# Third-pass start on the tensor engine and the softmax scratch output in the raw-Bass GNN kernel

A Trainium2 kernel in raw Bass, reviewed for correctness before it was run.

## The reference

~~~python
import numpy as np
import jax
import jax.numpy as jnp
def _softmax(x, axis=-1):
    return jax.nn.softmax(x, axis=axis)
def _gelu(x):
    return jax.nn.gelu(x, approximate=True)
def _silu(x):
    return jax.nn.silu(x)
def _sigmoid(x):
    return jax.nn.sigmoid(x)
def _layernorm(x, axis=-1, eps=1e-05):
    m = jnp.mean(x, axis=axis, keepdims=True)
    v = jnp.var(x, axis=axis, keepdims=True)
    return (x - m) / jnp.sqrt(v + eps)
def _scatter_add(tgt, idx, src, axis=0):
    return tgt.at[idx].add(src)
def _segment_sum(src, seg, n):
    return jax.ops.segment_sum(src, seg, n)
kernel_name = 'mk_gnn_preln_d2_gnn_r8_b52c8a'
def setup_inputs(seed: int=0):
    np.random.seed(seed)
    _w = jnp.asarray
    def _rec_inputs():
        import jax
        import jax.numpy as jnp
        _gk = jax.random.key(seed)
        x = -0.0003713 + 1 * jax.random.normal(jax.random.fold_in(_gk, 1), (6250, 128), jnp.float32)
        _s = jax.random.randint(jax.random.fold_in(_gk, 2), (50000,), 0, 6250, jnp.int32)
        _d = jax.random.randint(jax.random.fold_in(_gk, 3), (50000,), 0, 6250, jnp.int32)
        _loop = jnp.arange(6250, dtype=jnp.int32)
        src = jnp.concatenate([_s, _d, _loop])
        dst = jnp.concatenate([_d, _s, _loop])
        _o = jnp.argsort(dst, stable=True)
        src = src[_o]
        dst = dst[_o]
        edge_attr_128 = -4.0964e-05 + 1.00013 * jax.random.normal(jax.random.fold_in(_gk, 11), (106250, 128), jnp.float32)
        edge_weight = jax.random.uniform(jax.random.fold_in(_gk, 13), (106250,), jnp.float32, 0.0, 0.999999)
        return (x, src, dst, edge_attr_128, edge_weight)
    x, src, dst, edge_attr_128, edge_weight = _rec_inputs()
    def _L0_gnn_setup():
        import jax, jax.numpy as jnp
        import numpy as np
        N, E = (12500, 80000)
        D_IN, D_EDGE, D_OUT = (128, 128, 128)
        key = jax.random.key(seed)
        ks = jax.random.split(key, 7)
        x = jax.random.normal(ks[0], (N, D_IN), jnp.float32)
        src = jax.random.randint(ks[1], (E,), 0, N, dtype=jnp.int32)
        dst = jax.random.randint(ks[2], (E,), 0, N, dtype=jnp.int32)
        edge_index = jnp.stack([src, dst], axis=0)
        edge_weight = jax.random.uniform(ks[3], (E,), jnp.float32)
        edge_attr = jax.random.normal(ks[4], (E, D_EDGE), jnp.float32)
        W_msg = jax.random.normal(ks[5], (2 * D_IN + D_EDGE, D_OUT), jnp.float32) / jnp.sqrt(2.0 * D_IN + D_EDGE)
        W_self = jax.random.normal(ks[6], (D_IN, D_OUT), jnp.float32) / jnp.sqrt(float(D_IN))
        return {'x': x, 'edge_index': edge_index, 'edge_weight': edge_weight, 'edge_attr': edge_attr, 'W_msg': W_msg, 'W_self': W_self}
    _L0_gnn_all = _L0_gnn_setup()
    _L0_gnn_in = {k: v for k, v in _L0_gnn_all.items() if k in ('W_msg', 'W_self')}
    del _L0_gnn_all
    def _L1_gnn_setup():
        import jax, jax.numpy as jnp
        import numpy as np
        N = 6250
        E = 200000
        D_IN = 128
        D_HID = 128
        def _sage_conv(x, src, dst, W_l, b_l, W_r, num_nodes):
            msgs = x[src]
            agg = jax.ops.segment_sum(msgs, dst, num_segments=num_nodes)
            cnt = jax.ops.segment_sum(jnp.ones((src.shape[0],), x.dtype), dst, num_segments=num_nodes)
            mean = agg / jnp.maximum(cnt, 1.0)[:, None]
            return mean @ W_l.T + b_l + x @ W_r.T
        key = jax.random.key(seed)
        k_x, k_e, k1, k2, k3, k4 = jax.random.split(key, 6)
        x = jax.random.normal(k_x, (N, D_IN), dtype=jnp.float32)
        edge_index = jax.random.randint(k_e, (2, E), 0, N, dtype=jnp.int32)
        s1 = 1.0 / np.sqrt(D_IN)
        s2 = 1.0 / np.sqrt(D_HID)
        W1_l = jax.random.uniform(k1, (D_HID, D_IN), jnp.float32, -s1, s1)
        b1_l = jnp.zeros((D_HID,), jnp.float32)
        W1_r = jax.random.uniform(k2, (D_HID, D_IN), jnp.float32, -s1, s1)
        W2_l = jax.random.uniform(k3, (D_HID, D_HID), jnp.float32, -s2, s2)
        b2_l = jnp.zeros((D_HID,), jnp.float32)
        W2_r = jax.random.uniform(k4, (D_HID, D_HID), jnp.float32, -s2, s2)
        return {'x': x, 'edge_index': edge_index, 'W1_l': W1_l, 'b1_l': b1_l, 'W1_r': W1_r, 'W2_l': W2_l, 'b2_l': b2_l, 'W2_r': W2_r}
    _L1_gnn_all = _L1_gnn_setup()
    _L1_gnn_in = {k: v for k, v in _L1_gnn_all.items() if k in ('W1_l', 'b1_l', 'W1_r', 'W2_l', 'b2_l', 'W2_r')}
    del _L1_gnn_all
    return {'x': x, 'src': src, 'dst': dst, 'edge_attr_128': edge_attr_128, 'edge_weight': edge_weight, 'L0_gnn_W_msg': _L0_gnn_in['W_msg'], 'L0_gnn_W_self': _L0_gnn_in['W_self'], 'L1_gnn_W1_l': _L1_gnn_in['W1_l'], 'L1_gnn_b1_l': _L1_gnn_in['b1_l'], 'L1_gnn_W1_r': _L1_gnn_in['W1_r'], 'L1_gnn_W2_l': _L1_gnn_in['W2_l'], 'L1_gnn_b2_l': _L1_gnn_in['b2_l'], 'L1_gnn_W2_r': _L1_gnn_in['W2_r']}
def reference(x, src, dst, edge_attr_128, edge_weight, L0_gnn_W_msg, L0_gnn_W_self, L1_gnn_W1_l, L1_gnn_b1_l, L1_gnn_W1_r, L1_gnn_W2_l, L1_gnn_b2_l, L1_gnn_W2_r):
    import jax
    import jax.numpy as jnp
    def _L0_gnn_ref(x, edge_index, edge_weight, edge_attr, W_msg, W_self):
        import jax, jax.numpy as jnp
        import numpy as np
        N, E = (12500, 80000)
        D_IN, D_EDGE, D_OUT = (128, 128, 128)
        src, dst = (edge_index[0], edge_index[1])
        d = x.shape[1]
        W_i, W_j, W_e = (W_msg[:d], W_msg[d:2 * d], W_msg[2 * d:])
        h_i = x @ W_i
        h_j = x @ W_j
        msg = h_i[dst] + h_j[src] + edge_attr @ W_e
        msg = edge_weight[:, None] * msg
        agg = jax.ops.segment_sum(msg, dst, num_segments=x.shape[0])
        return agg + x @ W_self
    def _L1_gnn_ref(x, edge_index, W1_l, b1_l, W1_r, W2_l, b2_l, W2_r):
        import jax, jax.numpy as jnp
        import numpy as np
        N = 6250
        E = 200000
        D_IN = 128
        D_HID = 128
        def _sage_conv(x, src, dst, W_l, b_l, W_r, num_nodes):
            msgs = x[src]
            agg = jax.ops.segment_sum(msgs, dst, num_segments=num_nodes)
            cnt = jax.ops.segment_sum(jnp.ones((src.shape[0],), x.dtype), dst, num_segments=num_nodes)
            mean = agg / jnp.maximum(cnt, 1.0)[:, None]
            return mean @ W_l.T + b_l + x @ W_r.T
        src, dst = (edge_index[0], edge_index[1])
        num_nodes = x.shape[0]
        h = _sage_conv(x, src, dst, W1_l, b1_l, W1_r, num_nodes)
        h = jax.nn.relu(h)
        h = _sage_conv(h, src, dst, W2_l, b2_l, W2_r, num_nodes)
        return jax.nn.log_softmax(h, axis=-1)
    edge_index = jnp.stack([src, dst])
    h = jnp.maximum(_layernorm(x, axis=-1), 0.0)
    x = x + _L0_gnn_ref(h, edge_index, edge_weight, edge_attr_128, L0_gnn_W_msg, L0_gnn_W_self)
    h = jnp.maximum(_layernorm(x, axis=-1), 0.0)
    x = x + _L1_gnn_ref(h, edge_index, L1_gnn_W1_l, L1_gnn_b1_l, L1_gnn_W1_r, L1_gnn_W2_l, L1_gnn_b2_l, L1_gnn_W2_r)
    return x
_drawn_inputs = setup_inputs
def setup_inputs(seed=0):
    import zlib
    import numpy as np
    out = dict(_drawn_inputs(seed))
    spreads = {'L1_gnn_b1_l': (0.0, 0.8), 'L1_gnn_b2_l': (0.0, 0.613)}
    factors = {'L1_gnn_W1_l': 2.858, 'L1_gnn_W2_l': 2.669}
    for name, (base, spread) in spreads.items():
        noise = np.random.default_rng([zlib.crc32(name.encode()), seed]).standard_normal(out[name].shape)
        drawn = base * np.exp(spread * noise) if base else spread * noise
        out[name] = jnp.asarray(drawn.astype(out[name].dtype))
    for name, factor in factors.items():
        out[name] = (out[name] * factor).astype(out[name].dtype)
    return out
~~~

## The kernel before

This version failed with a data race:

~~~text
PsumBankConflict: PSUM bank conflict (core 0): PE WRITE(psB0) and the earlier Activation READ(psB0) both use PSUM bank 3, partitions 0-31, and nothing orders them: the earlier instruction is Activation instruction #143 and engine PE is only synchronized with Activation instructions through #142. Two engines may not access one 2048-byte PSUM bank within the same 32-partition quadrant at the same time, reads included and whether or not their bytes overlap (here partitions 0-127 on Activation and 0-127 on PE): the bank is one single-ported RAM per partition and the hardware does not arbitrate. On trn2 the NEFF runs to completion and NRT reports TRAINIUM_NC_ERROR_TYPE_PSUM_COLLISION (NRT_EXEC_COMPLETED_WITH_ERR, code 1004), a colliding read can return corrupted data and a colliding Activation or DVE write is mostly dropped; measured for every pairing of a PE write, an Activation read or write and a DVE read or write in one block, clean across quadrants and across banks. Order the two with a semaphore wait, or put them on different banks. (neuron-cc's scheduler fences such pairs, in a pass concourse does not run; Tile serializes the accesses to each PSUM bank.)
Prior Instruction I-796 : ACT Activation out=[dt.float32@h_sb_set:R[Activation_tmp_794][[6272, 128], [1, 128]]] in=[dt.float32@psB0_set:[[512, 128], [1, 128]], 0, 1, 0] func=ActivationFunctionType.Relu  update:S[h_ready2]++1
[cut]
~~~

~~~python
from contextlib import ExitStack
import concourse.bass as bass
from concourse import mybir
P = 128
NODES, EDGES, FEATS = 6250, 106250, 128
BLOCKS = -(-NODES // P)
TILES = 13
CHUNK = P * TILES
CHUNKS = -(-EDGES // CHUNK)
ACC = (BLOCKS + 1) * P
EPS = 1e-5
UNROLL = 7
STEPS = BLOCKS // UNROLL
PBANKS = 4
assert STEPS * UNROLL == BLOCKS and CHUNKS % 2 == 0
W_I, W_J, W_E, W_SELF, W1_L, W1_R, W2_L, W2_R = range(8)
def gnn_program(nc, x, src, dst, edge_attr, edge_weight, edge_valid, weights, biases, out):
    f32, i32 = mybir.dt.float32, mybir.dt.int32
    ALU = mybir.AluOpType
    ACT = mybir.ActivationFunctionType
    AX = mybir.AxisListType
    x_v = x.rearrange("(t p) f -> p t f", p=P)
    src_v = src.rearrange("(c p j) -> c p j", p=P, j=TILES)
    dst_v = dst.rearrange("(c p j) -> c p j", p=P, j=TILES)
    attr_v = edge_attr.rearrange("(c p j) f -> c p (j f)", p=P, j=TILES)
    factor_v = [a.rearrange("(c p j) -> c p j", p=P, j=TILES) for a in (edge_weight, edge_valid, edge_valid)]
    table = [nc.dram_tensor(f"h_table{n}", (BLOCKS * P, FEATS), f32, kind="Internal").ap() for n in range(3)]
    table_v = [t.rearrange("(t p) f -> p t f", p=P) for t in table]
    ctx = ExitStack()
    with ctx:
        def sb(name, shape, dt=f32):
            return ctx.enter_context(nc.sbuf_tensor(name, shape, dt))
        def ps(name):
            return ctx.enter_context(nc.psum_tensor(name, [P, 512], f32))
        def sem(name):
            return ctx.enter_context(nc.semaphore(name))
        x_sb = sb("x_sb", [P, BLOCKS, FEATS])
        h_sb = sb("h_sb", [P, BLOCKS, FEATS])
        hT = sb("hT", [P, BLOCKS * P])
        accA = sb("accA", [P, ACC])
        accE = sb("accE", [P, ACC])
        accN = sb("accN", [P, ACC])
        rows = [sb(f"rows{b}", [P, TILES, FEATS]) for b in range(2)]
        attr = [sb(f"attr{b}", [P, TILES, FEATS]) for b in range(2)]
        src_i = [sb(f"src_i{b}", [P, TILES], i32) for b in range(2)]
        dst_i = [sb(f"dst_i{b}", [P, TILES], i32) for b in range(2)]
        factor = [sb(f"factor{b}", [P, TILES]) for b in range(2)]
        dst_rel = [sb(f"dst_rel{b}", [P, TILES]) for b in range(2)]
        onehot = sb("onehot", [P, TILES, P])
        w_sb = sb("w_sb", [P, 8, FEATS])
        bias_row = sb("bias_row", [1, 2, FEATS])
        iota_i = sb("iota_i", [P, P], i32)
        iota_f = sb("iota_f", [P, P])
        ident = sb("ident", [P, P])
        ones = sb("ones", [P, P])
        eps_col = sb("eps_col", [P, 1])
        dst_all = sb("dst_all", [P, CHUNKS, TILES], i32)
        dst_min = sb("dst_min", [P, CHUNKS])
        dst_max = sb("dst_max", [P, CHUNKS])
        span = sb("span", [CHUNKS, 2])
        base_f = sb("base_f", [1, CHUNKS])
        top_f = sb("top_f", [1, CHUNKS])
        base_row = sb("base_row", [1, CHUNKS], i32)
        nwin_row = sb("nwin_row", [1, CHUNKS], i32)
        base_bc = sb("base_bc", [P, CHUNKS])
        stats = sb("stats", [P, BLOCKS, 6])
        meanvar = sb("meanvar", [P, BLOCKS, 2])
        std = sb("std", [P, BLOCKS])
        rstd = sb("rstd", [P, BLOCKS])
        shift = sb("shift", [P, BLOCKS])
        mark = sb("mark", [1, 1])
        pool_turn = sb("pool_turn", [P, 1])
        psA, psE, psN = ps("psA"), ps("psE"), ps("psN")
        psB = [ps(f"psB{n}") for n in range(PBANKS)]
        psS = ps("psS")
        bank = psB + [psA, psE, psN]
        const_in = sem("const_in")
        dst_in = sem("dst_in")
        consts = sem("consts")
        v_self = sem("v_self")
        a_self = sem("a_self")
        span_t = sem("span_t")
        windows = sem("windows")
        acc_zero = [sem(f"acc_zero{p}") for p in range(3)]
        sem_std = [sem(f"std{p}") for p in range(2)]
        sem_var = [sem(f"var{p}") for p in range(2)]
        norm_ready = [sem(f"norm_ready{p}") for p in range(2)]
        h_ready = [sem(f"h_ready{p}") for p in range(3)]
        h_turned = [sem(f"h_turned{p}") for p in range(3)]
        hT_ready = [sem(f"hT_ready{p}") for p in range(3)]
        table_out = [sem(f"table_out{p}") for p in range(3)]
        meta_in = [[sem(f"meta_in{p}{b}") for b in range(2)] for p in range(3)]
        attr_in = [sem(f"attr_in{b}") for b in range(2)]
        rows_in = [[sem(f"rows_in{p}{b}") for b in range(2)] for p in range(3)]
        hot_ready = [sem(f"hot_ready{p}") for p in range(3)]
        win_done = [sem(f"win_done{p}") for p in range(3)]
        chunk_done = [sem(f"chunk_done{p}") for p in range(3)]
        rel_ready = [sem(f"rel_ready{p}") for p in range(3)]
        added = [sem(f"added{p}") for p in range(3)]
        span_v = sem("span_v")
        turns = [sem(f"turns{p}") for p in range(3)]
        stats_ready = [sem(f"stats_ready{p}") for p in range(2)]
        sums_ready = [sem(f"sums_ready{p}") for p in range(3)]
        mixed = [sem(f"mixed{p}") for p in range(3)]
        mix_read = [sem(f"mix_read{p}") for p in range(3)]
        soft_max = sem("soft_max")
        soft_exp = sem("soft_exp")
        soft_ln = sem("soft_ln")
        out_ready = sem("out_ready")
        out_done = sem("out_done")
        block = ctx.enter_context(nc.Block())
        @block.sync
        def _(sp):
            sp.dma_start(dst_all[:, :, :], dst_v.rearrange("c p j -> p c j")).then_inc(dst_in, 16)
            sp.dma_start(x_sb[:, :, :], x_v).then_inc(const_in, 16)
            sp.dma_start(w_sb[:, :, :], weights.rearrange("w k f -> k w f")).then_inc(const_in, 16)
            sp.dma_start(bias_row[:, :, :], biases.rearrange("(a b) f -> a b f", a=1)).then_inc(const_in, 16)
            def load_chunk(p, b, c):
                for to, what in ((src_i, src_v), (dst_i, dst_v), (factor, factor_v[p])):
                    sp.dma_start(to[b][:, :], what[bass.ds(c, 1), :, :].rearrange("a p j -> p (a j)")).then_inc(meta_in[p][b], 16)
                if p == 0:
                    sp.dma_start(attr[b][:, :, :].rearrange("p j f -> p (j f)"),
                                 attr_v[bass.ds(c, 1), :, :].rearrange("a p n -> p (a n)")).then_inc(attr_in[b], 16)
            for p in range(3):
                if p > 0:
                    sp.wait_ge(chunk_done[p - 1], CHUNKS)
                for b in range(2):
                    load_chunk(p, b, b)
                sp.wait_ge(h_ready[p], BLOCKS)
                sp.dma_start(table_v[p], h_sb[:, :, :]).then_inc(table_out[p], 16)
                with sp.Fori(0, CHUNKS // 2 - 1) as i:
                    for b in range(2):
                        sp.wait_ge(chunk_done[p], i * 2 + (b + 1))
                        load_chunk(p, b, i * 2 + (b + 2))
            sp.wait_ge(out_ready, BLOCKS)
            sp.dma_start(out.rearrange("(t p) f -> p t f", p=P), h_sb[:, :, :]).then_inc(out_done, 16)
            sp.wait_ge(out_done, 16)
        @block.gpsimd
        def _(pool):
            pool.iota(iota_i[:, :], pattern=[[1, P]], base=0, channel_multiplier=0).then_inc(consts, 1)
            pool.memset(ones[:, :], 1.0).then_inc(consts, 1)
            pool.memset(eps_col[:, :], EPS).then_inc(consts, 1)
            pool.wait_ge(consts, 3)
            pool.tensor_copy(iota_f[:, :], iota_i[:, :]).then_inc(consts, 1)
            pool.affine_select(out=ident[:, :], in_=ones[:, :], compare_op=ALU.is_equal, fill=0.0,
                               base=0, pattern=[[-1, P]], channel_multiplier=1).then_inc(consts, 1)
            for p in range(3):
                if p > 0:
                    pool.wait_ge(mixed[p - 1], BLOCKS)
                pool.memset(accA[:, :], 0.0).then_inc(acc_zero[p], 1)
                if p == 0:
                    pool.memset(accE[:, :], 0.0).then_inc(acc_zero[p], 1)
                if p < 2:
                    pool.memset(accN[:, :], 0.0).then_inc(acc_zero[p], 1)
                pool.wait_ge(table_out[p], 16)
                if p > 0:
                    pool.wait_ge(turns[p - 1], CHUNKS + 1)
                pool.memset(pool_turn[:, :], 0.0).then_inc(turns[p], 1)
                with pool.Fori(0, CHUNKS // 2) as i:
                    for b in range(2):
                        c = i * 2 + b
                        pool.wait_ge(turns[p], c + 1)
                        pool.wait_ge(meta_in[p][b], i * 48 + 48)
                        pool.tensor_tensor(pool_turn[:, :], eps_col[:, :], eps_col[:, :], ALU.add).then_inc(turns[p], 1)
                        for j in range(TILES):
                            pool.indirect_dma_start(
                                out=rows[b][:, j, :], out_offset=None, in_=table[p][:, :],
                                in_offset=bass.IndirectOffsetOnAxis(ap=src_i[b][:, j:j + 1], axis=0),
                            ).then_inc(rows_in[p][b], 16)
        @block.scalar
        def _(act):
            act.wait_ge(consts, 5)
            for p in range(2):
                act.wait_ge(sem_var[p], BLOCKS)
                nc.scalar.activation(std[:, :], meanvar[:, :, 1], ACT.Sqrt, bias=eps_col[:, 0:1]).then_inc(sem_std[p], 1)
                act.wait_ge(norm_ready[p], 1)
                if p > 0:
                    act.wait_ge(table_out[p - 1], 16)
                with act.Fori(0, STEPS) as i:
                    for k in range(UNROLL):
                        t = i * UNROLL + k
                        nc.scalar.activation(h_sb[:, bass.ds(t, 1), :].rearrange("p a f -> p (a f)"),
                                             x_sb[:, bass.ds(t, 1), :].rearrange("p a f -> p (a f)"), ACT.Relu,
                                             bias=shift[:, bass.ds(t, 1)], scale=rstd[:, bass.ds(t, 1)]).then_inc(h_ready[p], 1)
            act.wait_ge(table_out[1], 16)
            with act.Fori(0, STEPS) as i:
                for k in range(UNROLL):
                    act.wait_ge(mixed[1], i * UNROLL + (k + 1))
                    nc.scalar.activation(h_sb[:, bass.ds(i * UNROLL + k, 1), :].rearrange("p a f -> p (a f)"),
                                         bank[k][:, 0:FEATS], ACT.Relu).then_inc(h_ready[2], 1)
            act.wait_ge(soft_max, 1)
            with act.Fori(0, STEPS) as i:
                for k in range(UNROLL):
                    t = i * UNROLL + k
                    nc.scalar.activation(onehot[:, k, :], h_sb[:, bass.ds(t, 1), :].rearrange("p a f -> p (a f)"), ACT.Exp,
                                         bias=shift[:, bass.ds(t, 1)], accum_out=rstd[:, bass.ds(t, 1)]).then_inc(soft_exp, 1)
            act.wait_ge(soft_exp, BLOCKS)
            nc.scalar.activation(std[:, :], rstd[:, :], ACT.Ln).then_inc(soft_ln, 1)
        @block.tensor
        def _(pe):
            pe.wait_ge(consts, 5)
            pe.wait_ge(span_v, 2)
            nc.tensor.transpose(psS[0:CHUNKS, 0:P], dst_min[:, :], ident[:, :]).then_inc(span_t, 1)
            nc.tensor.transpose(psS[0:CHUNKS, P:2 * P], dst_max[:, :], ident[:, :]).then_inc(span_t, 1)
            pe.wait_ge(span_v, 4)
            for n in range(2):
                nc.tensor.matmul(psS[0:1, n * CHUNKS:(n + 1) * CHUNKS], span[:, n:n + 1], ident[0:CHUNKS, 0:CHUNKS],
                                 start=True, stop=True).then_inc(span_t, 1)
            pe.wait_ge(span_v, 6)
            nc.tensor.matmul(psS[:, 0:CHUNKS], ones[0:1, :], base_f[0:1, :], start=True, stop=True).then_inc(span_t, 1)
            def turn(p):
                for t in range(BLOCKS):
                    pe.wait_ge(h_ready[p], t + 1)
                    if t >= UNROLL:
                        pe.wait_ge(hT_ready[p], t - UNROLL + 1)
                    nc.tensor.transpose(bank[t % UNROLL][:, 0:P], h_sb[:, t, :], ident[:, :]).then_inc(h_turned[p], 1)
            def mix(p):
                terms = {0: ((accN, W_I), (accA, W_J), (accE, W_E), (hT, W_SELF)),
                         1: ((accA, W1_L), (hT, W1_R)), 2: ((accA, W2_L), (hT, W2_R))}[p]
                read_out = h_ready[2] if p == 1 else mix_read[p]
                for t in range(BLOCKS):
                    if t >= UNROLL:
                        pe.wait_ge(read_out, t - UNROLL + 1)
                    to = bank[t % UNROLL][:, 0:FEATS]
                    for n, (cols, w) in enumerate(terms):
                        last = nc.tensor.matmul(to, cols[:, t * P:(t + 1) * P], w_sb[:, w, :],
                                                start=(n == 0), stop=(p == 0 and n == len(terms) - 1))
                    if p > 0:
                        last = nc.tensor.matmul(to, ones[0:1, :], bias_row[0:1, p - 1, :], start=False, stop=True)
                    last.then_inc(mixed[p], 1)
            pe.wait_ge(const_in, 48)
            for p in range(3):
                turn(p)
                pe.wait_ge(hT_ready[p], BLOCKS)
                wins = pe.alloc_register(f"pe_wins{p}")
                pe.reg_mov(wins, 0)
                with pe.Fori(0, CHUNKS // 2) as i:
                    for b in range(2):
                        nwin = pe.value_load(nwin_row[0:1, bass.ds(i * 2 + b, 1)], min_val=1, max_val=BLOCKS)
                        with pe.Fori(0, nwin) as w:
                            pe.reg_add(wins, wins, 1)
                            count = pe.snap(wins, min_val=1, max_val=CHUNKS * BLOCKS)
                            pe.wait_ge(rows_in[p][b], (i + 1) * (16 * TILES))
                            if p == 0:
                                pe.wait_ge(attr_in[b], (i + 1) * 16)
                            pe.wait_ge(hot_ready[p], count)
                            sums = [(psA, rows[b])] + [(psE, attr[b])] * (p == 0) + [(psN, None)] * (p < 2)
                            for to, lhs in sums:
                                for j in range(TILES):
                                    last = nc.tensor.matmul(to[:, 0:P], lhs[:, j, :] if lhs is not None else ones[:, :],
                                                            onehot[:, j, :], start=(j == 0), stop=(j == TILES - 1))
                            last.then_inc(win_done[p], 1)
                pe.wait_ge(sums_ready[p], 1)
                mix(p)
        @block.vector
        def _(dve):
            chain = [0]
            def settle(instruction):
                chain[0] += 1
                instruction.then_inc(v_self, 1)
                dve.wait_ge(v_self, chain[0])
            dve.wait_ge(dst_in, 16)
            nc.vector.tensor_reduce(dst_min[:, :], dst_all[:, :, :], AX.X, ALU.min).then_inc(span_v, 1)
            nc.vector.tensor_reduce(dst_max[:, :], dst_all[:, :, :], AX.X, ALU.max).then_inc(span_v, 1)
            dve.wait_ge(span_t, 2)
            nc.vector.tensor_reduce(span[:, 0:1], psS[0:CHUNKS, 0:P], AX.X, ALU.min).then_inc(span_v, 1)
            nc.vector.tensor_reduce(span[:, 1:2], psS[0:CHUNKS, P:2 * P], AX.X, ALU.max).then_inc(span_v, 1)
            dve.wait_ge(span_t, 4)
            nc.vector.tensor_copy(base_f[:, :], psS[0:1, 0:CHUNKS]).then_inc(span_v, 1)
            nc.vector.tensor_copy(top_f[:, :], psS[0:1, CHUNKS:2 * CHUNKS]).then_inc(span_v, 1)
            dve.wait_ge(span_v, 6)
            nc.vector.tensor_copy(base_row[:, :], base_f[:, :]).then_inc(windows, 1)
            settle(nc.vector.tensor_tensor(nwin_row[:, :], top_f[:, :], base_f[:, :], ALU.subtract))
            settle(nc.vector.tensor_scalar(nwin_row[:, :], nwin_row[:, :], P.bit_length() - 1, None, ALU.arith_shift_right))
            nc.vector.tensor_scalar(nwin_row[:, :], nwin_row[:, :], 1, None, ALU.add).then_inc(windows, 1)
            dve.wait_ge(span_t, 5)
            nc.vector.tensor_copy(base_bc[:, :], psS[:, 0:CHUNKS]).then_inc(windows, 1)
            dve.wait_ge(windows, 3)
            dve.wait_ge(const_in, 48)
            dve.wait_ge(consts, 5)
            def normalise(p):
                with dve.Fori(0, STEPS) as i:
                    for k in range(UNROLL):
                        t = i * UNROLL + k
                        nc.vector.bn_stats(stats[:, bass.ds(t, 1), :].rearrange("p a f -> p (a f)"),
                                           x_sb[:, bass.ds(t, 1), :].rearrange("p a f -> p (a f)")).then_inc(stats_ready[p], 1)
                dve.wait_ge(stats_ready[p], BLOCKS)
                for t in range(BLOCKS):
                    nc.vector.bn_aggr(meanvar[:, t, :], stats[:, t, :]).then_inc(sem_var[p], 1)
                dve.wait_ge(sem_std[p], 1)
                settle(nc.vector.reciprocal(rstd[:, :], std[:, :]))
                nc.vector.scalar_tensor_tensor(out=shift[:, :], in0=meanvar[:, :, 0], scalar=-1.0, in1=rstd[:, :],
                                               op0=ALU.mult, op1=ALU.mult).then_inc(norm_ready[p], 1)
            def keep_turned(p):
                with dve.Fori(0, STEPS) as i:
                    for k in range(UNROLL):
                        dve.wait_ge(h_turned[p], i * UNROLL + (k + 1))
                        nc.vector.tensor_copy(hT[:, bass.ds((i * UNROLL + k) * P, P)], bank[k][:, 0:P]).then_inc(hT_ready[p], 1)
            def segment_sums(p):
                wins = dve.alloc_register(f"dve_wins{p}")
                dve.reg_mov(wins, 0)
                dve.wait_ge(acc_zero[p], 3 - p)
                nc.vector.memset(mark[:, :], 0.0).then_inc(added[p], 1)
                sums = [(psA, accA)] + [(psE, accE)] * (p == 0) + [(psN, accN)] * (p < 2)
                with dve.Fori(0, CHUNKS // 2) as i:
                    for b in range(2):
                        c = dve.snap(i * 2 + b, min_val=0, max_val=CHUNKS - 1)
                        nwin = dve.value_load(nwin_row[0:1, bass.ds(c, 1)], min_val=1, max_val=BLOCKS)
                        base = dve.value_load(base_row[0:1, bass.ds(c, 1)], min_val=0, max_val=NODES - 1)
                        dve.wait_ge(meta_in[p][b], (i + 1) * 48)
                        nc.vector.tensor_scalar(dst_rel[b][:, :], dst_i[b][:, :], base_bc[:, bass.ds(c, 1)], None,
                                                ALU.subtract).then_inc(rel_ready[p], 1)
                        with dve.Fori(0, nwin) as w:
                            count = dve.snap(wins, min_val=0, max_val=CHUNKS * BLOCKS)
                            dve.wait_ge(rel_ready[p], count + c + 1)
                            for j in range(TILES):
                                last = nc.vector.tensor_scalar(onehot[:, j, :], iota_f[:, :], dst_rel[b][:, j:j + 1],
                                                               factor[b][:, j:j + 1], ALU.is_equal, ALU.mult)
                            last.then_inc(hot_ready[p], 1)
                            dve.wait_ge(added[p], count + 1)
                            dve.wait_ge(win_done[p], count + 1)
                            nc.vector.tensor_scalar(dst_rel[b][:, :], dst_rel[b][:, :], float(P), None,
                                                    ALU.subtract).then_inc(rel_ready[p], 1)
                            at = nc.s_assert_within(base + w * P, 0, BLOCKS * P, skip_runtime_bounds_check_because=
                                                    "the last window starts at or below the chunk's greatest destination")
                            for frm, to in sums:
                                last = nc.vector.tensor_tensor(to[:, bass.ds(at, P)], to[:, bass.ds(at, P)], frm[:, 0:P], ALU.add)
                            last.then_inc(added[p], 1)
                            dve.reg_add(wins, wins, 1)
                        nc.vector.memset(mark[:, :], 0.0).then_inc(chunk_done[p], 1)
                dve.wait_ge(chunk_done[p], CHUNKS)
            used = BLOCKS * P
            normalise(0)
            keep_turned(0)
            segment_sums(0)
            dve.wait_ge(hT_ready[0], BLOCKS)
            nc.vector.tensor_tensor(accN[:, 0:used], accN[:, 0:used], hT[:, :], ALU.mult).then_inc(sums_ready[0], 1)
            with dve.Fori(0, STEPS) as i:
                for k in range(UNROLL):
                    t = i * UNROLL + k
                    dve.wait_ge(mixed[0], t + 1)
                    x_t = x_sb[:, bass.ds(t, 1), :].rearrange("p a f -> p (a f)")
                    nc.vector.tensor_tensor(x_t, x_t, bank[k][:, 0:FEATS], ALU.add).then_inc(mix_read[0], 1)
            dve.wait_ge(mix_read[0], BLOCKS)
            normalise(1)
            keep_turned(1)
            segment_sums(1)
            settle(nc.vector.tensor_scalar(accN[:, 0:used], accN[:, 0:used], 1.0, None, ALU.max))
            settle(nc.vector.reciprocal(accN[:, 0:used], accN[:, 0:used]))
            nc.vector.tensor_tensor(accA[:, 0:used], accA[:, 0:used], accN[:, 0:used], ALU.mult).then_inc(sums_ready[1], 1)
            keep_turned(2)
            segment_sums(2)
            nc.vector.tensor_tensor(accA[:, 0:used], accA[:, 0:used], accN[:, 0:used], ALU.mult).then_inc(sums_ready[2], 1)
            dve.wait_ge(table_out[2], 16)
            with dve.Fori(0, STEPS) as i:
                for k in range(UNROLL):
                    t = i * UNROLL + k
                    dve.wait_ge(mixed[2], t + 1)
                    nc.vector.tensor_copy(h_sb[:, bass.ds(t, 1), :].rearrange("p a f -> p (a f)"),
                                          bank[k][:, 0:FEATS]).then_inc(mix_read[2], 1)
            dve.wait_ge(mix_read[2], BLOCKS)
            nc.vector.tensor_reduce(shift[:, :], h_sb[:, :, :], AX.X, ALU.max, negate=True).then_inc(soft_max, 1)
            dve.wait_ge(soft_max, 1)
            dve.wait_ge(soft_ln, 1)
            settle(nc.vector.tensor_tensor(shift[:, :], shift[:, :], std[:, :], ALU.subtract))
            with dve.Fori(0, STEPS) as i:
                for k in range(UNROLL):
                    t = i * UNROLL + k
                    h_t = h_sb[:, bass.ds(t, 1), :].rearrange("p a f -> p (a f)")
                    nc.vector.scalar_tensor_tensor(out=h_t, in0=h_t, scalar=shift[:, bass.ds(t, 1)],
                                                   in1=x_sb[:, bass.ds(t, 1), :].rearrange("p a f -> p (a f)"),
                                                   op0=ALU.add, op1=ALU.add).then_inc(out_ready, 1)
def kernel(x, src, dst, edge_attr_128, edge_weight, L0_gnn_W_msg, L0_gnn_W_self, L1_gnn_W1_l, L1_gnn_b1_l,
           L1_gnn_W1_r, L1_gnn_W2_l, L1_gnn_b2_l, L1_gnn_W2_r):
    import numpy as np
    from concourse import bacc
    from concourse.bass_utils import run_bass_kernel_spmd
    def padded(a, rows, value=0):
        a = np.asarray(a)
        full = np.full((rows,) + a.shape[1:], value, a.dtype)
        full[:a.shape[0]] = a
        return full
    edges = CHUNKS * CHUNK
    w_msg = np.asarray(L0_gnn_W_msg)
    arrays = {
        "x": padded(x, BLOCKS * P),
        "src": padded(src, edges),
        "dst": padded(dst, edges, NODES - 1),
        "edge_attr": padded(edge_attr_128, edges),
        "edge_weight": padded(edge_weight, edges),
        "edge_valid": padded(np.ones(EDGES, np.float32), edges),
        "weights": np.stack([w_msg[:P], w_msg[P:2 * P], w_msg[2 * P:], np.asarray(L0_gnn_W_self)]
                            + [np.asarray(w).T for w in (L1_gnn_W1_l, L1_gnn_W1_r, L1_gnn_W2_l, L1_gnn_W2_r)]),
        "biases": np.stack([np.asarray(L1_gnn_b1_l), np.asarray(L1_gnn_b2_l)]),
    }
    nc = bacc.Bacc("TRN2", target_bir_lowering=False, num_devices=1)
    aps = [nc.dram_tensor(k, a.shape, mybir.dt.from_np(a.dtype), kind="ExternalInput").ap() for k, a in arrays.items()]
    out = nc.dram_tensor("out", (BLOCKS * P, FEATS), mybir.dt.float32, kind="ExternalOutput").ap()
    gnn_program(nc, *aps, out)
    r = run_bass_kernel_spmd(nc, [arrays], core_ids=[0])
    return r.results[0]["out"][:NODES]
~~~

## The change

The kernel runs one edge-weighted message layer and two mean-aggregation layers over sorted edges, then adds a log-softmax to the residual. The change makes the tensor engine wait until every first-SAGE-layer block has been read out of PSUM before it starts the third round of transposes in the same banks. It also moves the discarded elementwise output of the softmax `Exp` from seven slots of the `onehot` buffer to `accE`, which is no longer needed by then and has a separate slice for each block.

~~~diff
--- before.py
+++ after.py
@@ -191,9 +191,9 @@
             act.wait_ge(soft_max, 1)
             with act.Fori(0, STEPS) as i:
                 for k in range(UNROLL):
                     t = i * UNROLL + k
-                    nc.scalar.activation(onehot[:, k, :], h_sb[:, bass.ds(t, 1), :].rearrange("p a f -> p (a f)"), ACT.Exp,
+                    nc.scalar.activation(accE[:, bass.ds(t * P, P)], h_sb[:, bass.ds(t, 1), :].rearrange("p a f -> p (a f)"), ACT.Exp,
                                          bias=shift[:, bass.ds(t, 1)], accum_out=rstd[:, bass.ds(t, 1)]).then_inc(soft_exp, 1)
             act.wait_ge(soft_exp, BLOCKS)
             nc.scalar.activation(std[:, :], rstd[:, :], ACT.Ln).then_inc(soft_ln, 1)
         @block.tensor
@@ -229,8 +229,10 @@
                         last = nc.tensor.matmul(to, ones[0:1, :], bias_row[0:1, p - 1, :], start=False, stop=True)
                     last.then_inc(mixed[p], 1)
             pe.wait_ge(const_in, 48)
             for p in range(3):
+                if p == 2:
+                    pe.wait_ge(h_ready[2], BLOCKS)
                 turn(p)
                 pe.wait_ge(hT_ready[p], BLOCKS)
                 wins = pe.alloc_register(f"pe_wins{p}")
                 pe.reg_mov(wins, 0)
~~~

## The check

The check is the build for the chip, then a run in the instruction-level simulator with its race detector on. The run must end, and the outputs must be finite and agree with the reference within bounds. The ways it can end:

A. it passes
B. a data race: two accesses to the same memory (SBUF, PSUM or DRAM) that nothing orders, a PSUM bank conflict among them
C. a semaphore race: a wait that different increments can meet, or an increment or clear that is not ordered with a wait and can change what the wait sees
D. deadlock or hang: instructions wait on each other for ever, whether the build finds the cycle, the simulator stops, or the run times out
E. NaN or inf turns up in an output or on the way
F. wrong values: finite, but they differ from the reference by more than the check allows
G. a read of memory that was never written or still holds another tile's data, or an access out of bounds
H. the build refuses the kernel: no space, an operand or instruction that the hardware rules do not allow, or a check of the builder such as low-precision accumulation
I. the chip stops the program with an error

## The review, before the run

**PSUM banks at the start of pass 2 (the reported conflict).** `mix(1)` leaves blocks 42 to 48 in `bank[0]` to `bank[6]`. Its last wait, at t = 48, is `h_ready[2] >= 42`. The old `turn(2)` waited only for `h_ready[2] >= 1` before it wrote `bank[0]`, while ScalarE's read of block 42 could still be open. With 100 activations in the first two passes, that read is #143, as the message says.

The new `pe.wait_ge(h_ready[2], BLOCKS)` asks for all 49 increments. Each one sits on the activation that reads the bank, so all seven banks are free. VectorE reads the banks only after `h_turned[2]`, so it is also behind ScalarE.

**Deadlock from the new wait.** The 49 increments need `mixed[1]` up to 49 and `table_out[1]`. PE has issued all of `mix(1)` before the wait, and ScalarE needs nothing later from PE. There is no cycle.

**Other bank reuse in pass 2.**
- In `turn(2)`, t >= 7 waits for `hT_ready[2] >= t-6`, which is VectorE's copy of the same bank's previous block.
- Window sums write `psA` after `hT_ready[2] >= 49`. Later windows wait on `hot_ready`, which follows VectorE's add in program order.
- `mix(2)` starts after `sums_ready[2]`, then trails `mix_read[2]` by seven. `Exp` reads SBUF only.

**`accE` as scratch.** The greatest slice is 48*128 + 128 = 6272, within `ACC` = 6400. Its last users are VectorE's pass-0 adds and PE's `mix(0)`. ScalarE waits for `soft_max`, which VectorE raises after `mixed[2] >= 49`, so both are ordered. Pool clears `accE` only at p = 0. The 49 slices are disjoint, so no write overlaps another, and nobody reads them.

**`rstd`, `shift`, `std` in the tail.**
- `accum_out` fills 49 separate columns of `rstd`. `act.wait_ge(soft_exp, BLOCKS)` precedes the `Ln`.
- VectorE rewrites `shift` after `soft_ln`, behind every `Exp` that read it.
- `std` was last read by the reciprocal before `norm_ready[1]`, on which ScalarE waited.

**`h_sb` and `hT`.** VectorE overwrites `h_sb` after `table_out[2] >= 16`, and `mixed[2]` covers PE's transposes. `keep_turned(2)` overwrites `hT` after `h_turned[2]`, which PE raises after all `mix(1)` reads. The final DMA waits for `out_ready >= 49`.

**Counts in pass 2.**
- `acc_zero[2]` gets 1 and is awaited at 3-2 = 1.
- `meta_in[2][b]` gets 48 per chunk and `rows_in[2][b]` gets 13*16 = 208. Both are awaited at full totals.
- A buffer's next load follows `chunk_done`, so DMAs of two chunks never share a partial count.
- `rel_ready` is c+1 plus the windows done, exactly the wait. `turns[2]` starts at 1 and rises once per chunk.

**Pool's p = 2 clear of `accA`** waits for `mixed[1] >= 49`, after PE's last read. `accN` is not cleared there, so the reciprocal counts survive for the second mean.

**Indices and values.** Windows reach at most 6272 + 128 = 6400. Padded edges have zero weight and validity. Padded nodes normalise to zero through `EPS`, and their zero counts become 1 through `ALU.max`. Layer 0's three sums, the transposed SAGE weights and the one-row bias matmul match the reference. Subtracting the row maximum keeps `Exp` finite, and `h - max - ln(sum) + x` is the required result.

**Build rules.** The new output is fp32 SBUF with the same kind of dynamic slice as `hT`. No space is added. The VectorE operands with two SBUF inputs start at partition 0, so the quadrant hang described in the Trainium skill's "VectorE: DVE Perf Modes" does not apply.

**Least trusted place.** The softmax tail and pass 2's window loop come after the earlier stop and have no run behind them. `accum_out` must overwrite `rstd` rather than add to its old contents. No ordering gap was found there.

Chances: A 80%, B 7%, C 2%, D 2%, E 1%, F 5%, G 1%, H 1%, I 1%.

Forecast: A.

## The result

The version passed the check.

## Why

**PSUM banks between `mix(1)` and `turn(2)`.** The earlier run stopped on PE writing `psB0` with nothing to order that write after an Activation read of `psB0`, instruction #143. PE was synchronised only through #142.

The code gives the same numbers. ScalarE runs one Sqrt and 49 Relu activations in each of the first two passes, 100 in all. The 43rd read of the third group, block 42, is then #143, and 42 % 7 = 0 is `bank[0]`. The last wait in `mix(1)`, at t = 48, is `pe.wait_ge(read_out, t - UNROLL + 1)`, which asks for 42.

The added `pe.wait_ge(h_ready[2], BLOCKS)` asks for 49. Each increment sits on the activation that reads a bank, so blocks 42 to 48, one in each of the seven banks, have been read before the first transpose. The earlier failure and this pass together decide this place.

A smaller count would not have served. A wait for 43 frees only `bank[0]`, and bank k needs 43 + k unless a separate wait precedes each transpose. Position matters too. Had the line stood before the call `mix(1)`, PE would have waited there for 49 Relu results. ScalarE, in its third Relu loop, would have waited at `act.wait_ge(mixed[1], i * UNROLL + (k + 1))` for matmuls later in PE's stream. Both slips are not run.

**The same boundary one pass earlier.** `turn(1)` needs no such line. Its `h_ready[1]` comes after `norm_ready[1]`, and VectorE gives that only after `dve.wait_ge(mix_read[0], BLOCKS)`, when every bank has been read. In pass 2 the bank reader and the producer of `h_ready[2]` are the same activations, so the semaphore rises one block at a time.

**`accE` as scratch.** Its real users are Pool's clear, VectorE's adds and PE's `mix(0)`, all in pass 0. ScalarE writes it after `act.wait_ge(soft_max, 1)`, which follows `mix_read[2] >= 49` and therefore all of `mixed[2]`. The slices `bass.ds(t * P, P)` are disjoint and end at 6272 of 6400 columns. The seven `onehot` slots would each have been written seven times, with no wait between the writes. No run shows whether the detector would have reported that, because the earlier run stopped before the tail. Whether the second edit was needed is not settled.

**The softmax sums.** `accum_out=rstd[:, bass.ds(t, 1)]` targets a tensor that still holds the second normalisation's reciprocals. The values agreed, which fits an overwrite. The bounds are not printed, so the pass alone does not prove it. `act.wait_ge(soft_exp, BLOCKS)` keeps `Ln` behind all 49 sums, and `dve.wait_ge(soft_ln, 1)` keeps the rewrite of `shift` behind its readers.

**Window sums in pass 2.** The first write to `psA` follows `pe.wait_ge(hT_ready[p], BLOCKS)`. Each later window waits on `hot_ready[p]`. The one-hot operations that raise it come after the previous add in VectorE's stream, so this link rests on VectorE finishing in order. The detector accepted it.

## On a chip

The Trainium skill's "PSUM — Partial Sum Buffer" says colliding readers can get wrong data near the edge of the overlap even when no error is raised, so a chip run must compare values and not only the status. The skill's "ScalarE: Activation LUTs" measures table error for `Exp` and `Sqrt`, and nothing shown says how closely the simulator follows those tables. No chip run is shown.

## The review in hindsight

The review was right. The deciding step was to count `mix(1)`'s last wait as 42, place the unordered read at block 42 and `bank[0]`, and match it to #143 in the earlier message. The new count of 49 could then be shown to cover all seven banks, and a look at what ScalarE needs ruled out a deadlock.

It has one gap. It proved `accE` safe as scratch but did not ask why `onehot` was given up. The old output rewrote each slot every trip, and nothing in the activation loop waited between those writes. That did not affect the forecast.

Its doubt about `accum_out` was fairly placed, since `rstd` held old values and the earlier run had not reached the tail.

## What to carry to other kernels

When PE rotates through PSUM banks with a wait that trails by the number of banks, the last round of reads may still be open when the loop ends. Before the next phase writes those banks, check that some wait covers the final count, either directly or through a chain such as `mix_read` to `norm_ready` to `h_ready`. When one semaphore both marks data ready and marks a bank read, its low counts belong to early blocks and say nothing of the last ones.
